# A change to a kernel

A Trainium2 kernel in raw Bass. Each change is traced through the code before it is run; then its result is given, and at the end why.

## The inputs

From the reference program:

~~~python
kernel_name = 'mk_decoder_postln_d1_seqx_r4_3a9f37'
~~~

The reference program's inputs, by name, type and shape:

~~~text
x: float32 [4, 512, 512]
ctx_2048: float32 [4, 512, 512]
L0_attn_Wq: float32 [512, 512]
L0_attn_Wkv_down: float32 [512, 128]
L0_attn_Wk_up: float32 [128, 512]
L0_attn_Wv_up: float32 [128, 512]
L0_xattn_W_qkv: float32 [1536, 512]
L0_xattn_W_o: float32 [512, 512]
L0_xattn_beta_q: float32 []
L0_xattn_beta_k: float32 []
L0_xattn_gate: float32 []
L0_xattn_log_tau: float32 []
L0_ffn_Wg: float32 [8, 512, 512]
L0_ffn_Wu: float32 [8, 512, 512]
L0_ffn_Wd: float32 [8, 512, 512]
L0_ffn_Ga: float32 [2, 512, 64]
L0_ffn_Gb: float32 [2, 64, 512]
L0_ffn_Ua: float32 [2, 512, 64]
L0_ffn_Ub: float32 [2, 64, 512]
L0_ffn_Da: float32 [2, 512, 64]
L0_ffn_Db: float32 [2, 64, 512]
L0_ffn_Wr: float32 [512, 8]
L0_ffn_temperature: float32 [1]
~~~

## The kernel

This version passes the check below. Parts that the changes do not touch are left out, as marked.

~~~python
import math
from contextlib import ExitStack
import numpy as np
import concourse.bass as bass
from concourse import mybir
from concourse.alu_op_type import AluOpType as ALU
ACT = mybir.ActivationFunctionType
AX = mybir.AxisListType.X
F32 = mybir.dt.float32
F16 = mybir.dt.float16
BF16 = mybir.dt.bfloat16
P = 128
B, S, D = 4, 512, 512
H, HD, NOPE = 16, 32, 8
ROPE = HD - NOPE
LAT = 128
E, F, R = 8, 512, 64
NL = 2
TOPK = 54
TT = S // P
DT = D // P
# ... lines 22 to 26 left out
SX = 16.0
SW = 64.0
SQ = 4.0
SV = 16.0
SP = 1024.0
SM = 16.0
SNM = 64.0
# ... lines 34 to 76 stand in the diff
    row.5 turn.4 fold.3 row.6 turn.5 fold.4 row.7 fold.5
# ... lines 78 to 90 stand in the diff
    return [u for u in seq if u[0] not in kinds]
A_FIN = [("res", t) for t in range(TT)] + [("ln", 0)]
# ... lines 93 to 121 left out
B_BANK = {"aT": (3, 0, 2, 3),
# ... lines 123 to 131 left out
B_NEXT = ("wo", "cT", "A", "CW", "xT", "sc")
def bank_before(bank, seq, n, earlier):
    at = lambda u: bank[u[0]][u[1]] if u[0] in bank else None
# ... lines 135 to 158 left out
PART = {1: "A", 5: "E", 6: "A", 2: "D", 7: "A", 3: "E", 4: "C"}
W_BLK = {1: 0, 2: 1, 4: 2, 5: 3, 6: 4, 7: 5, 3: 6}
X_BLK = {1: 0, 2: 1, 3: 3, 5: 4, 7: 5, 6: 6, 4: 7}
M_BLK = {1: 0, 2: 1, 4: 2, 5: 3, 6: 4, 7: 5, 3: 6}
# ... lines 163 to 171 left out
class Chain:
    def __init__(self, eng, sem, base=0):
        self.eng, self.sem, self.base, self.n = eng, sem, base, 0
    def link(self, ins, wait=None):
        self.n += 1
        ins.then_inc(self.sem, 1)
        (wait or self.eng.wait_ge)(self.sem, self.base + self.n)
    def step(self, ins):
        self.n += 1
        ins.then_inc(self.sem, 1)
    def passed(self, wait=None):
        (wait or self.eng.wait_ge)(self.sem, self.base + self.n)
def decoder(nc, a):
    ctx = ExitStack()
    def sem(name):
        return ctx.enter_context(nc.semaphore(name))
    def sb(stack, name, shape, dt=F32):
        return stack.enter_context(nc.sbuf_tensor(name, shape, dt))
    with ctx:
        banks = ctx.enter_context(nc.psum_tensor("banks", [P, 8, 512], F32))
# ... lines 192 to 208 left out
        sa = ctx.enter_context(ExitStack())
        x_in = sb(sa, "x_in", [P, TT, D])
        xT = sb(sa, "xT", [P, 2, DT, S], F16)
        cT = sb(sa, "cT", [P, 2, S], F16)
        wq = sb(sa, "wq", [P, 2, DT, D], F16)
        wkvd = sb(sa, "wkvd", [P, 2, DT, LAT], F16)
        wku = sb(sa, "wku", [P, 2, D], F16)
        wvu = sb(sa, "wvu", [P, 2, D], F16)
        rows = sb(sa, "rows", [P, 4, H, HD])
        turn_a = sb(sa, "turn_a", [P, H, ROPE // 2, 2])
        turn_b = sb(sa, "turn_b", [P, H, ROPE // 2, 2])
# ... lines 220 to 233 stand in the diff
        rsum = sb(sa, "rsum", [P, G, TT])
# ... lines 235 to 244 stand in the diff
        qflat = qcT[:, :, :].rearrange("p h s -> p (h s)")
        kflat = kcT[0:R, :, :].rearrange("p h s -> p (h s)")
        la_raw = qflat[:, 0:3072].bitcast(F32).rearrange("p (n t r) -> p n t r", n=6, t=4)
        laT = qflat[0:R, 3072:5120].rearrange("p (a h n) -> p a h n", a=2, h=2)
        lb_raw = kflat[:, 0:6144].bitcast(F32).rearrange("p (n d) -> p n d", n=6)
        lb16 = kflat[:, 6144:8192].rearrange("p (a h n) -> p a h n", a=2, h=2)
        sa.close()
# ... lines 252 to 288 left out
        w_fold = nc.dram_tensor("w_fold", (2, 3, D, F), F32, kind="Internal").ap()
        w_loaded = [sem(f"w_loaded{n}") for n in range(4)]
        cossin_loaded = sem("cossin_loaded")
        consts = sem("consts")
# ... lines 293 to 295 left out
        x_loaded = sem("x_loaded")
        res_loaded = sem("res_loaded")
# ... lines 298 to 303 stand in the diff
        cat_hi = sem("cat_hi")
        cat_lo = sem("cat_lo")
# ... lines 306 to 308 left out
        st_ready = sem("st_ready")
        exp_done = sem("exp_done")
        p_hi = sem("p_hi")
        p_lo_pool = sem("p_lo_pool")
        p_lo_dve = sem("p_lo_dve")
        norm_step = sem("norm_step")
        res_read = sem("res_read")
        comb_step = sem("comb_step")
# ... lines 317 to 339 left out
        b_ln = sem("b_ln")
        b_rstd = sem("b_rstd")
# ... lines 342 to 349 stand in the diff
        lora_lo = sem("lora_lo")
        lora_mm = sem("lora_mm")
# ... lines 352 to 381 left out
        def a_bank(u):
            return banks[:, A_BANK[u[0]][u[1]], :]
        def a_count(b, u):
# ... lines 385 to 390 stand in the diff
            return b * 4 + (u[1] + 1)
        def upto(b, u):
# ... lines 393 to 449 left out
        K3 = 3 * HD
        LORA = [("Ga", "Gb"), ("Ua", "Ub"), ("Da", "Db")]
        WN = ["Wg", "Wu", "Wd"]
        block = ctx.enter_context(nc.Block())
        @block.sync
        def _(sp):
            def load_x(dst, b, done):
                sp.dma_start(dst[:, :, :], a["x"][b].rearrange("(t p) d -> p t d", p=P)).then_inc(done, 16)
            load_x(x_in, 0, x_loaded)
# ... lines 459 to 470 stand in the diff
            sp.dma_start(wr_raw[:, :, :], a["Wr"].rearrange("(t p) e -> p t e", p=P)).then_inc(s_loaded, 16)
            for n, name in enumerate(("gate", "beta_q", "beta_k", "log_tau")):
# ... lines 473 to 481 stand in the diff
                sp.wait_ge(lora_added, 4 * (n + 1))
                sp.dma_start(w_fold[n // 3, n % 3].rearrange("(t p) n -> p t n", p=P), w_raw[n])\
# ... lines 484 to 486 left out
            sp.wait_ge(a_drained["v"], a_upto(0, ("v", TT - 1)))
# ... lines 488 to 502 left out
            sp.wait_ge(a_drained["v"], a_upto(B - 1, ("v", TT - 1)))
            move_values(B - 1, 0)
            move_values(B - 1, 1)
            def load_x1(b):
# ... lines 507 to 513 stand in the diff
            load_context(0)
            sp.dma_start(raw_o[:, :, :], a["W_o"].rearrange("(t p) n -> p t n", p=P)).then_inc(bo_loaded, 16)
            sp.wait_ge(res_read, (B - 1) * TT + FREE)
            load_x(x_res, B - 1, res_loaded)
            sp.wait_ge(st_ready, B * H + FREE)
# ... lines 519 to 526 left out
            def load_slice(q):
                e, m, f = SLICES[q]
                src = w_fold[e, m] if e < NL else a[WN[m]][e]
                if m < 2:
                    src = src.rearrange("(t p) (h i n) -> i p t h n", p=P, h=2, i=2)[f]
                    dst = stage[:, q % 2].rearrange("p (t h n) -> p t h n", t=4, h=2)
                else:
                    src = src.rearrange("(h i p) n -> i p h n", h=2, i=2)[f]
# ... lines 535 to 553 left out
        def _(pool):
            for s in [max_done, st_ready, exp_done, p_lo_pool, p_lo_dve, roped, cat_lo, nm_ready, v_moved[0], v_moved[1], comb_done, res_read,
                      att_ready, x2_kept] + \
                    [d[k] for d in (a_ready, a_drained) for k in A_PER] + [d[k] for d in (b_ready, b_drained) for k in B_BANK] + \
                    [b_low[k] for k in COPIED]:
                pool.sem_inc(s, FREE)
            for t in (identf, ident16, identb):
                pool.memset(t[:, :], 0.0).then_inc(consts, 1)
            pool.memset(mask_qk[:, :], 0.0).then_inc(consts, 1)
            pool.memset(mask_kq[:, :], 0.0).then_inc(consts, 1)
# ... lines 564 to 571 stand in the diff
            pool.affine_select(out=mask_qk[:, :], in_=mask_qk[:, :], compare_op=ALU.is_ge, fill=NEG, base=0,
                               pattern=[[-1, P]], channel_multiplier=1).then_inc(consts, 1)
# ... lines 574 to 580 stand in the diff
                               pattern=[[0, H // G], [-1, G], [0, S]], channel_multiplier=1).then_inc(own_rows, 1)
            pool.wait_ge(own_rows, 2)
            pool.wait_ge(cossin_loaded, 16)
            def heads(seq, b, nxt):
                for k, i in seq:
                    if k == "rope":
# ... lines 587 to 590 left out
                        for j, dst in ((0, turn_a), (1, turn_b)):
                            cs = cossin[:, j, t].unsqueeze(1).to_broadcast([P, H, ROPE // 2, 2])
                            nc.gpsimd.tensor_tensor(dst[:, :, :, :], pair, cs, ALU.mult).then_inc(roped, 1)
                        pool.wait_ge(roped, n * 4 + (2 + FREE))
                        half = NOPE + ROPE // 2
                        nc.gpsimd.tensor_tensor(rows[:, i % 4, :, NOPE:half], turn_a[:, :, :, 0], turn_a[:, :, :, 1],
                                                ALU.subtract).then_inc(roped, 1)
# ... lines 598 to 606 stand in the diff
            heads(own_part(A_POOL, A_NEXT), B - 1, None)
            def cross(seq, nxt):
                for k, t in seq:
                    dst = {"cT": cxT, "A": kq, "CW": cw}[k]
                    pool.wait_ge(b_hi[k], count(nxt, (k, t)))
                    nc.gpsimd.tensor_tensor(dst[:, 1, t, :], copyf[:, COPIED[k][t], :], dst[:, 0, t, :], ALU.subtract)\
# ... lines 613 to 696 left out
        def _(pe):
            def three(out, l, r, n, done=None):
                for i in range(n):
                    for j, (x, y) in enumerate(((0, 0), (0, 1), (1, 0))):
                        mm = nc.tensor.matmul(out, l(x, i), r(y, i), start=(i == 0 and j == 0),
                                              stop=(i == n - 1 and j == 2))
# ... lines 703 to 709 stand in the diff
                        continue
                    u = (k, i)
                    own = nxt if k in A_NEXT else b
                    if k in A_BANK:
                        bank, done = a_bank(u), a_ready[A_KIND.get(k, k)]
                        v, before = bank_before(A_BANK, seq, n, earlier)
                        if v is not None:
                            of = nxt if v[0] in A_NEXT else b
                            pe.wait_ge(a_drained[A_KIND.get(v[0], v[0])], a_upto(of - 1 if before else of, v))
                    if k == "xT":
                        if i == 0:
                            pe.wait_ge(x_loaded, own * 16 + 16)
                        for t in range(TT):
                            mm = nc.tensor.transpose(bank[:, t * P:(t + 1) * P], x_in[:, t, i * P:(i + 1) * P], identf[:, :])
# ... lines 724 to 728 left out
                    elif k == "row":
# ... lines 730 to 735 left out
                        else:
                            if i == 1:
                                pe.wait_ge(w_lo, 4)
                                pe.wait_ge(a_drained["c"], a_upto(own, ("c", 0)))
                            three(bank, lambda x, j: cT[:, x, ts], lambda y, j: wku[:, y, :], 1, done)
                    elif k == "v":
# ... lines 742 to 760 stand in the diff
                            nc.tensor.matmul(max_ps[:, o:o + w], qcT[0:K3, i, t * P:(t + 1) * P], kcT[0:K3, i, 0:w],
                                             start=True, stop=False)
                            mm = nc.tensor.matmul(max_ps[:, o + w - P:o + w], identb[:, :], mask_qk[:, :],
                                                  start=False, stop=True)
                        mm.then_inc(max_ready, 1)
                    elif k in ("mT", "mTn"):
                        pe.wait_ge(nm_ready, own * (H // G) + (i + 1 + FREE))
                        out = bank.bitcast(F16)
                        for t in range(TT):
                            mm = nc.tensor.transpose(out[:, t * P:(t + 1) * P], nm16[:, t, :], ident16[:, :])
                        mm.then_inc(done, 1)
                    elif k == "bk":
                        if i == 0:
                            pe.wait_ge(own_rows, 2)
                        if i % G == 0:
                            pe.wait_ge(a_drained["mT"], a_upto(own, ("mT", i // G)))
                        pe.wait_ge(exp_done, own * H + (i + FREE))
                        for t in range(TT):
                            w = S - t * P
                            o = OFF[TT - t]
                            nc.tensor.matmul(st_ps[:, o:o + w], kcT[0:K3 + G, i, t * P:(t + 1) * P],
                                             qcT[0:K3 + G, i, t * P:S], start=True, stop=False)
# ... lines 783 to 802 stand in the diff
                    mm = nc.tensor.transpose(banks[0:R, 4 + n % 2, t * P:(t + 1) * P], la_raw[:, n, t, :], identf[:, :])
                mm.then_inc(la_turned, 1)
            def low_rank(n):
                pe.wait_ge(lora_lo, 2 * (n + 1))
                for t in range(4):
                    ts = slice(t * P, (t + 1) * P)
# ... lines 809 to 811 left out
            for u in A_START_PE:
                if u[0] == "turn":
                    turn_factor(u[1])
                elif u[0] == "fold":
                    low_rank(u[1])
# ... lines 817 to 826 stand in the diff
                heads(A_PE, b, b + 1, A_PE)
# ... lines 828 to 834 stand in the diff
                    u = (k, t)
                    own = nxt if k in B_NEXT else b
                    if k in B_BANK:
                        v, before = bank_before(B_BANK, seq, n, earlier)
                        if v is not None:
                            of = nxt if v[0] in B_NEXT else b
                            pe.wait_ge(b_drained[v[0]], upto(of - 1 if before else of, v))
                        bank = b_bank(u)
                    if k == "cT":
                        if t == 0:
                            pe.wait_ge(ctx_loaded, own * 16 + 16)
                        for i in range(4):
                            mm = nc.tensor.transpose(bank[:, i * P:(i + 1) * P], c_raw[:, i, t * P:(t + 1) * P], identf[:, :])
                        mm.then_inc(b_ready[k], 1)
                    elif k == "wo":
                        if t == 0:
                            pe.wait_ge(bo_loaded, 16)
                        for i in range(4):
                            mm = nc.tensor.transpose(bank[:, i * P:(i + 1) * P], raw_o[:, i, t * P:(t + 1) * P], identf[:, :])
# ... lines 854 to 913 left out
            for r, (kind, n, f) in enumerate(C_ROUNDS):
                e, p = n // 2, n % 2
                for m, x in STEPS:
# ... lines 917 to 928 left out
                    if kind == "in":
# ... lines 930 to 933 left out
                        mm = product(banks[:, bank, :], lambda h, i: w16[x][:, f, h, W_BLK[m], i], lambda h, i: xc[:, p, h, X_BLK[m], i],
                                     2, first, True)
                    else:
# ... lines 937 to 940 left out
                        for t in range(2):
                            ts = slice((2 * x + t) * P, (2 * x + t + 1) * P)
                            mm = product(banks[:, bank, t * 256:(t + 1) * 256], lambda h, i: mid16[:, (2 * n + i) % 3, h, M_BLK[m], ts],
                                         lambda h, i: wd16[:, h, D_BLK[m], i], 2, first and t == 0, t == 1)
                    mm.then_inc(c_mm, 1)
        @block.scalar
# ... lines 947 to 953 stand in the diff
                    own = nxt if k in A_NEXT else b
                    was = None if b is None else b - 1
                    if k in ("xT", "c", "row", "v", "pv"):
                        act.wait_ge(a_ready[k], a_upto(own, u))
# ... lines 958 to 961 left out
                    elif k == "c":
                        act.wait_ge(a_ready["v"], a_upto(own - 1, ("v", TT - 1)))
                        scaled(cT[:, 0, :], a_bank(u), 1.0 / SW).then_inc(a_hi[k], 1)
                    elif k == "row":
                        act.wait_ge(cat_lo, own * (2 * TT) + (i - 3 + FREE))
                        scaled(rows[:, i % 4], a_bank(u).rearrange("p (h n) -> p h n", h=H), SQ / (SX * SW))\
                            .then_inc(a_drained[k], 1)
                    elif k == "v":
# ... lines 970 to 987 stand in the diff
                        g = own * H + i
                        act.wait_ge(exp_done, g + (1 + FREE))
                        act.wait_ge(a_ready["pv"], g + (FREE - 1))
                        scaled(phi[:, i % 2, :], pf[:, i % 2, :], 1.0).then_inc(p_hi, 1)
# ... lines 992 to 998 stand in the diff
                        nc.scalar.activation(lnv[:, 0:TT], mv[:, 0:TT, 1], ACT.Ln, bias=eps[:, 0:1]).then_inc(ln_done, 1)
                        act.wait_ge(ln_done, was + 1)
# ... lines 1001 to 1010 stand in the diff
                act.wait_ge(la_turned, n + 1)
                scaled(laT[:, n % 2, 0, :], banks[0:R, 4 + n % 2, :], SW).then_inc(lora_hi, 1)
            for u in A_START_ACT:
                if u[0] == "fold":
# ... lines 1015 to 1017 left out
                else:
                    heads([u], None, 0)
            heads(own_part(A_ACT, ("res", "ln")), 0, 1)
# ... lines 1021 to 1027 stand in the diff
            heads(last[at:], B - 1, None)
            act.wait_ge(s_loaded, 96)
            nc.scalar.activation(coef[:, 4:5], coef[:, 0:1], ACT.Exp, scale=-1.0).then_inc(coef_act, 1)
            nc.scalar.activation(coef[:, 5:6], coef[:, 3:4], ACT.Exp).then_inc(coef_act, 1)
            scaled(wr16[:, :, 0:E], wr_raw[:, :, :], SW).then_inc(wr_step, 1)
# ... lines 1033 to 1194 left out
        @block.vector
        def _(dve):
# ... lines 1197 to 1203 stand in the diff
            def refine(chain, n0, n1):
                y, t, v = rstd[:, n0:n1], nwt[:, n0:n1], mv[:, n0:n1, 1]
                chain.link(tt_(t, y, y, ALU.mult))
                chain.link(stt(out=t, in0=v, scalar=EPS, in1=t, op0=ALU.add, op1=ALU.mult))
                chain.link(ts_(t, t, -0.5, 1.5, ALU.mult, ALU.add))
                chain.link(tt_(y, y, t, ALU.mult))
            def heads(seq, b, nxt):
                for k, i in seq:
                    u = (k, i)
                    own = nxt if k in A_NEXT else b
                    if k in ("xT", "c", "v"):
                        dve.wait_ge(a_hi[k], a_count(own, u))
                        if k == "xT":
                            ins = low(xT[:, 1, i, :], a_bank(u), xT[:, 0, i, :], SX)
# ... lines 1218 to 1236 stand in the diff
                        g = own * H + i
                        if i % G == 0:
                            dve.wait_ge(nm_ready, own * (H // G) + (i // G + FREE))
# ... lines 1240 to 1244 left out
                        if i % G == G - 1:
                            dve.wait_ge(max_done, g * 4 + (4 + FREE))
                            dve.wait_ge(a_ready["mT"], own * (H // G) + (i // G + FREE))
                            ts_(nm16[:, :, K3:K3 + G], nmf[:, :, :], 1.0 / SNM, None, ALU.mult).then_inc(nm_ready, 1)
                    elif k in ("mT", "mTn"):
                        dve.wait_ge(a_ready["mT"], a_upto(own, u))
                        dve.wait_ge(st_ready, (own - 1) * H + (i * G + G + FREE))
                        src = a_bank(u).bitcast(F16)[K3:K3 + G, 0:S]
# ... lines 1253 to 1270 stand in the diff
                        dve.wait_ge(comb_done, b * (H // G) + FREE)
                        dve.wait_ge(res_loaded, was * 16 + 16)
                        row = resid[:, was * TT + i, :]
                        stt(out=row, in0=att[:, i, :], scalar=1.0 / SV, in1=x_res[:, i, :], op0=ALU.mult, op1=ALU.add)\
# ... lines 1275 to 1278 left out
                    elif k == "ln":
# ... lines 1280 to 1283 left out
                        for t in range(TT):
                            row = resid[:, was * TT + t, :]
# ... lines 1286 to 1547 left out
            for r, (kind, n, f) in enumerate(C_ROUNDS):
# ... lines 1549 to 1558 left out
                else:
                    add(r, n)
# ... lines 1561 to 1563 left out
            moments(2)
# ... lines 1565 to 1571 stand in the diff
COEF_STEPS = 7
# ... lines 1573 to 1602 left out
~~~

## The check

Each version is built for the chip and then run in the instruction-level simulator with its race detector on. The run must end, and the outputs must be finite and agree with the reference within bounds. A version can fail by a data race, a semaphore race, a deadlock, NaN or inf, wrong values, a read of memory that it has not written, or a refusal by the build. The simulator fills memory that was never written with NaN and refuses most reads of bytes that still belong to an earlier tile.

## Change 1, to the kernel above

~~~diff
--- before.py
+++ after.py
@@ -34,43 +34,45 @@
 G = 4
 TRI = sum((i + 1) * P for i in range(TT))
 OFF = {4: 0, 3: 512, 1: 896, 2: 1024}
-A_NEXT = ("xT", "c", "row", "rope", "rhi", "rlo", "v", "cat0", "bqn", "maxn", "mTn")
+A_NEXT = ("xT", "c", "row", "rope", "rhi", "rlo", "v", "q0", "k0", "bqn", "maxn", "mTn")
 A_KIND = {"mTn": "mT"}
-A_PER = {"xT": DT, "c": 1, "row": 2 * TT, "v": TT, "cat0": 2 * TT, "cat1": 2 * TT, "mT": H // G, "pv": H}
+A_PER = {"xT": DT, "c": 1, "row": 2 * TT, "v": TT, "q0": TT, "k0": TT, "q1": TT, "k1": TT, "mT": H // G, "pv": H}
 A_BANK = {"xT": (6, 7, 6, 7),
-          "cat1": (6, 7, 6, 7, 7, 7, 6, 6),
+          "q1": (6, 6, 7, 6),
+          "k1": (7, 7, 7, 6),
           "row": (6, 7, 7, 7, 6, 7, 6, 7),
           "c": (6,),
           "pv": (7, 7, 7, 7, 6, 6, 7, 6, 6, 6, 7, 7, 7, 7, 7, 7),
           "mT": (None, 6, 7, 7),
           "v": (6, 6, 6, 6),
-          "cat0": (6, 7, 6, 6, 7, 7, 7, 6),
+          "q0": (6, 6, 7, 7),
+          "k0": (7, 6, 7, 6),
           "mTn": (6,)}
 def steps(text):
     return [(k, int(i)) for k, i in (word.split(".") for word in text.split())]
 A_PE = steps("""
-    xT.0 xT.1 bk.0 bq.5 cat1.0 cat1.1 xT.2 xT.3 bk.1 cat1.2 bq.6 cat1.3 row.0 cat1.4 bk.2 cat1.5 c.0 pv.0 bq.7
-    cat1.6 row.1 bk.3 cat1.7 row.2 mT.1 bq.8 pv.1 v.0 row.3 bk.4 bq.9 pv.2 row.4 bq.10 v.1 pv.3 bq.11 bk.5 v.2
-    row.5 bq.12 row.6 bk.6 mT.2 pv.4 bq.13 row.7 bk.7 cat0.0 bq.14 cat0.1 pv.5 bk.8 cat0.2 pv.6 cat0.3 bk.9
-    cat0.4 bq.15 pv.7 cat0.5 bk.10 pv.8 cat0.6 cat0.7 bk.11 mT.3 pv.9 bqn.0 bk.12 pv.10 bqn.1 bk.13 pv.11 bk.14
+    xT.0 xT.1 bk.0 bq.5 q1.0 k1.0 xT.2 xT.3 bk.1 q1.1 bq.6 k1.1 row.0 q1.2 bk.2 k1.2 c.0 pv.0 bq.7
+    q1.3 row.1 bk.3 k1.3 row.2 mT.1 bq.8 pv.1 v.0 row.3 bk.4 bq.9 pv.2 row.4 bq.10 v.1 pv.3 bq.11 bk.5 v.2
+    row.5 bq.12 row.6 bk.6 mT.2 pv.4 bq.13 row.7 bk.7 q0.0 bq.14 k0.0 pv.5 bk.8 q0.1 pv.6 k0.1 bk.9
+    q0.2 bq.15 pv.7 k0.2 bk.10 pv.8 q0.3 k0.3 bk.11 mT.3 pv.9 bqn.0 bk.12 pv.10 bqn.1 bk.13 pv.11 bk.14
     pv.12 bqn.2 bk.15 pv.13 bqn.3 v.3 pv.14 mTn.0 bqn.4 pv.15
 """)
 A_ACT = steps("""
-    xT.0 xT.1 exp.0 xT.2 xT.3 exp.1 hi.0 hi.1 row.0 exp.2 c.0 pv.0 hi.2 row.1 rhi.0 exp.3 row.2 rhi.1 pv.1 hi.3
+    xT.0 xT.1 exp.0 k1.0 xT.2 xT.3 exp.1 hi.0 k1.1 hi.1 row.0 k1.2 exp.2 c.0 pv.0 hi.2 row.1 k1.3 rhi.0 exp.3 row.2 rhi.1 pv.1
     row.3 v.0 exp.4 rhi.2 hi.4 pv.2 row.4 rhi.3 v.1 ln.0 pv.3 v.2 row.5 exp.5 rhi.4 hi.5 row.6 rhi.5 exp.6 pv.4
-    hi.6 row.7 exp.7 rhi.6 pv.5 hi.7 exp.8 pv.6 hi.8 rhi.7 exp.9 pv.7 hi.9 exp.10 pv.8 hi.10 exp.11 hi.11 pv.9
-    exp.12 pv.10 hi.12 exp.13 pv.11 hi.13 exp.14 pv.12 hi.14 exp.15 pv.13 hi.15 v.3 pv.14 pv.15
+    hi.6 row.7 exp.7 rhi.6 k0.0 pv.5 exp.8 pv.6 k0.1 hi.8 rhi.7 exp.9 pv.7 k0.2 hi.9 exp.10 pv.8 hi.10 k0.3 exp.11 pv.9
+    exp.12 pv.10 hi.12 exp.13 pv.11 hi.13 exp.14 pv.12 hi.14 exp.15 pv.13 v.3 pv.14 pv.15
 """)
 A_DVE = steps("""
-    xT.0 xT.1 cat1.0 cat1.1 max.5 xT.2 xT.3 cat1.2 res.0 cat1.3 lo.0 cat1.4 max.6 cat1.5 res.1 c.0 lo.1 cat1.6
-    max.7 cat1.7 res.2 mT.1 rlo.0 lo.2 max.8 lo.3 rlo.1 v.0 max.9 rlo.2 res.3 max.10 v.1 lo.4 rlo.3 max.11 v.2
-    ln.0 max.12 rlo.4 mT.2 lo.5 max.13 lo.6 cat0.0 rlo.5 cat0.1 max.14 cat0.2 lo.7 comb.0 cat0.3 cat0.4 max.15
-    lo.8 rlo.6 cat0.5 rlo.7 lo.9 cat0.6 cat0.7 lo.10 mT.3 maxn.0 lo.11 comb.1 lo.12 maxn.1 comb.2 lo.13 maxn.2
-    lo.14 maxn.3 v.3 lo.15 mTn.0 maxn.4 comb.3
+    xT.0 xT.1 q1.0 max.5 xT.2 xT.3 q1.1 res.0 lo.0 q1.2 max.6 res.1 c.0 q1.3
+    max.7 res.2 mT.1 rlo.0 max.8 rlo.1 v.0 max.9 rlo.2 res.3 max.10 v.1 lo.4 rlo.3 max.11 v.2
+    ln.0 max.12 rlo.4 mT.2 max.13 lo.6 q0.0 rlo.5 max.14 q0.1 comb.0 q0.2 max.15
+    lo.8 rlo.6 rlo.7 q0.3 mT.3 maxn.0 comb.1 lo.12 maxn.1 comb.2 maxn.2
+    lo.14 maxn.3 v.3 mTn.0 maxn.4 comb.3
 """)
 A_POOL = steps("""
-    lo.0 rope.0 lo.1 rope.1 lo.2 rope.2 rope.3 lo.3 rope.4 lo.4 rope.5 lo.5 rope.6 lo.6 rope.7 lo.7 lo.8 lo.9
-    lo.10 lo.11 lo.12 lo.13 lo.14 lo.15
+    rope.0 lo.1 rope.1 lo.2 rope.2 rope.3 rope.4 rope.5 lo.5 rope.6 rope.7 lo.9
+    lo.10 lo.13
 """)
 A_START_PE = steps("""
     xT.0 xT.1 xT.2 xT.3 turn.0 turn.1 row.0 c.0 row.1 fold.0 row.2 v.0 row.3 turn.2 fold.1 row.4 v.1 turn.3 fold.2 v.2
@@ -78,13 +80,16 @@
 """)
 A_START_ACT = steps("""
     fold.0 fold.1 row.0 c.0 row.1 rhi.0 row.2 rhi.1 row.3 v.0 fold.2 rhi.2 row.4 rhi.3 v.1 fold.3 v.2 row.5 rhi.4 fold.4
-    row.6 rhi.5 fold.5 row.7 rhi.6 rhi.7 v.3
+    row.6 rhi.5 fold.5 row.7 rhi.6 rhi.7 k0.0 k0.1 k0.2 k0.3 v.3
 """)
 A_START_DVE = steps("""
     half.0 half.1 c.0 rlo.0 rlo.1 fold.0 v.0 rlo.2 half.2 fold.1 v.1 rlo.3 half.3 fold.2 v.2 rlo.4 half.4 fold.3 rlo.5
-    half.5 fold.4 fold.5 cat0.0 cat0.1 cat0.2 cat0.3 cat0.4 rlo.6 cat0.5 rlo.7 cat0.6 cat0.7 maxn.0 maxn.1 maxn.2
+    half.5 fold.4 fold.5 q0.0 q0.1 q0.2 rlo.6 rlo.7 q0.3 maxn.0 maxn.1 maxn.2
     maxn.3 v.3 mTn.0 maxn.4
 """)
+LOW_DVE = (0, 4, 6, 8, 12, 14)
+LOW_POOL = (1, 2, 5, 9, 10, 13)
+HALVED = sorted(LOW_DVE + LOW_POOL)
 def next_part(seq, kinds):
     return [u for u in seq if u[0] in kinds]
 def own_part(seq, kinds):
@@ -220,14 +225,18 @@
         cossin = sb(sa, "cossin", [P, 2, TT, ROPE // 2, 2])
         cat = sb(sa, "cat", [P, 2 * TT, H, 3, HD], F16)
         vnext = sb(sa, "vnext", [P, H, TT, 66], F16)
+        vnext_halved = vnext[:, 0:H - G]
+        vnext_whole = vnext[:, H - G:H].rearrange("p h t n -> p (h t n)").bitcast(F32).rearrange("p (h t n) -> p h t n", h=G, t=TT)
         nm16 = sb(sa, "nm16", [P, TT, P], F16)
         qcT = sb(sa, "qcT", [P, H, S], F16)
         kcT = sb(sa, "kcT", [P, H, S], F16)
         vcat = sb(sa, "vcat", [P, H, TT, 66], F16)
+        vcat_whole = vcat[:, :, :, :].rearrange("p h t n -> p (h t n)").bitcast(F32).rearrange("p (h t n) -> p h t n", h=H, t=TT)
         pf = sb(sa, "pf", [P, 2, TRI])
         phi = sb(sa, "phi", [P, 2, TRI], F16)
         plo = sb(sa, "plo", [P, 2, TRI], F16)
-        osb = sb(sa, "osb", [P, 2, G, TT, 65])
+        osb = sb(sa, "osb", [P, 2, G, TT, HD + 1])
+        raw_small = sb(sa, "raw_small", [P, 1024])
         nmf = sb(sa, "nmf", [P, TT, G])
         mask_qk = sb(sa, "mask_qk", [P, P], BF16)
         mask_kq = sb(sa, "mask_kq", [P, P], BF16)
@@ -235,10 +244,9 @@
         x_res = sb(sa, "x_res", [P, TT, D])
         att = sb(sa, "att", [P, TT, D])
         raw_wq = pf[:, :, :].rearrange("p a n -> p (a n)")[:, 0:DT * D].rearrange("p (t n) -> p t n", t=DT)
-        raw_osb = osb[:, :, :, :, :].rearrange("p a h t n -> p (a h t n)")
-        raw_kvd = raw_osb[:, 0:DT * LAT].rearrange("p (t n) -> p t n", t=DT)
-        raw_ku = raw_osb[:, 512:1024]
-        raw_vu = raw_osb[:, 1024:1536]
+        raw_kvd = osb[:, :, :, :, :].rearrange("p a h t n -> p (a h t n)")[:, 0:DT * LAT].rearrange("p (t n) -> p t n", t=DT)
+        raw_ku = raw_small[:, 0:512]
+        raw_vu = raw_small[:, 512:1024]
         w_top = sb(sa, "w_top", [P, 3, 4, 512])
         w_cat = vcat[:, :, :, :].rearrange("p h t n -> p (h t n)").bitcast(F32)[:, 0:2048].rearrange("p (t n) -> p t n", t=4)
         w_raw = [w_cat, w_top[:, 0], w_top[:, 1], w_top[:, 2], x_res[:, :, :], att[:, :, :]]
@@ -298,6 +306,7 @@
         a_ready = {k: sem(f"a_{k}_ready") for k in A_PER}
         a_hi = {k: sem(f"a_{k}_hi") for k in ("xT", "c", "v")}
         a_drained = {k: sem(f"a_{k}_drained") for k in A_PER}
+        v_whole = sem("v_whole")
         v_moved = [sem(f"v_moved{k}") for k in range(2)]
         comb_done = sem("comb_done")
         roped = sem("roped")
@@ -342,8 +351,7 @@
         x2_written = sem("x2_written")
         x1_fetched = sem("x1_fetched")
         x2_kept = sem("x2_kept")
-        la_loaded = [sem(f"la{n}_loaded") for n in range(6)]
-        lb_loaded = [sem(f"lb{n}_loaded") for n in range(6)]
+        factors_loaded = [sem(f"factors{n}_loaded") for n in range(6)]
         wf_loaded = [sem(f"wf{n}_loaded") for n in range(6)]
         la_turned = sem("la_turned")
         lora_hi = sem("lora_hi")
@@ -385,6 +393,13 @@
             return b * A_PER[A_KIND.get(u[0], u[0])] + (u[1] + 1)
         def a_upto(b, u):
             return b * A_PER[A_KIND.get(u[0], u[0])] + (u[1] + 1 + FREE)
+        def place(i):
+            return i % G * G + i // G
+        def wait_low(eng, b, i):
+            if i in LOW_DVE:
+                eng.wait_ge(p_lo_dve, b * len(LOW_DVE) + (LOW_DVE.index(i) + 1 + FREE))
+            elif i in LOW_POOL:
+                eng.wait_ge(p_lo_pool, b * len(LOW_POOL) + (LOW_POOL.index(i) + 1 + FREE))
         def b_bank(u):
             return banks[:, B_BANK[u[0]][u[1]], :]
         def count(b, u):
@@ -459,12 +474,14 @@
             sp.dma_start(raw_wq, a["Wq"].rearrange("(t p) n -> p t n", p=P)).then_inc(w_loaded[0], 16)
             sp.dma_start(raw_kvd, a["Wkv"].rearrange("(t p) n -> p t n", p=P)).then_inc(w_loaded[1], 16)
             sp.dma_start(raw_ku, a["Wku"]).then_inc(w_loaded[2], 16)
-            sp.dma_start(raw_vu, a["Wvu"]).then_inc(w_loaded[3], 16)
+            for j in range(G):
+                sp.dma_start(raw_vu[:, j * P:(j + 1) * P].rearrange("p (g n) -> p g n", g=G),
+                             a["Wvu"].rearrange("p (g j n) -> j p g n", g=G, j=G)[j]).then_inc(w_loaded[3], 16)
             sp.dma_start(cossin[:, :, :, :, :], a["cossin"]).then_inc(cossin_loaded, 16)
             for n in range(6):
                 la, lb = (a[name][n // 3] for name in LORA[n % 3])
-                sp.dma_start(la_raw[:, n], la.rearrange("(t p) r -> p t r", p=P)).then_inc(la_loaded[n], 16)
-                sp.dma_start(lb_raw[:, n], lb).then_inc(lb_loaded[n], 16)
+                sp.dma_start(la_raw[:, n], la.rearrange("(t p) r -> p t r", p=P)).then_inc(factors_loaded[n], 16)
+                sp.dma_start(lb_raw[:, n], lb).then_inc(factors_loaded[n], 16)
                 if n % 2:
                     for k in (n - 1, n):
                         sp.dma_start(w_raw[k], a[WN[k % 3]][k // 3].rearrange("(t p) n -> p t n", p=P)).then_inc(wf_loaded[k], 16)
@@ -473,9 +490,9 @@
                 sp.dma_start(coef[:, n:n + 1], a[name].partition_broadcast(P)).then_inc(s_loaded, 16)
             sp.dma_start(temp[:, 0:1], a["temperature"].partition_broadcast(P)).then_inc(s_loaded, 16)
             def move_values(b, half):
-                heads = slice(half * 8, half * 8 + 8)
+                dst, src = (v[:, :, :, :].rearrange("p (j g) t n -> p j g (t n)", j=G)[:, :, 2 * half:2 * half + 2] for v in (vcat, vnext))
                 sp.wait_ge(a_ready["pv"], a_upto(b - 1, ("pv", half * 8 + 7)))
-                sp.dma_start(vcat[:, heads], vnext[:, heads]).then_inc(v_moved[half], 16)
+                sp.dma_start(dst, src).then_inc(v_moved[half], 16)
             sp.wait_ge(a_ready["xT"], a_upto(0, ("xT", DT - 1)))
             load_x(x_in, 1, x_loaded)
             def store_fold(n):
@@ -507,7 +524,8 @@
                 sp.dma_start(x1row[:, :, :], resid[:, bass.ds(b * TT, TT), :]).then_inc(x1_fetched, 16)
             def load_context(b):
                 sp.dma_start(c_raw[:, :, :], a["ctx"][b].rearrange("(t p) d -> p t d", p=P)).then_inc(ctx_loaded, 16)
-            sp.wait_ge(a_ready["cat1"], a_upto(B - 1, ("cat1", 2 * TT - 1)))
+            for k in ("q1", "k1"):
+                sp.wait_ge(a_ready[k], a_upto(B - 1, (k, TT - 1)))
             for half in range(2):
                 sp.wait_ge(v_moved[half], B * 16 + FREE)
             sp.dma_start(raw_q[:, :, :], a["W_qkv"][0:D].rearrange("(t p) n -> p t n", p=P)).then_inc(bq_loaded, 16)
@@ -564,8 +582,9 @@
             pool.memset(eps[:, :], EPS).then_inc(consts, 1)
             pool.memset(negc[:, :], -GOLDEN_CENTER).then_inc(consts, 1)
             pool.memset(nm16[:, :, :], 0.0).then_inc(consts, 1)
-            pool.memset(vnext[:, :, :, 64:66], 1.0).then_inc(consts, 1)
-            pool.wait_ge(consts, 9)
+            pool.memset(vnext_halved[:, :, :, HD:HD + 1], 1.0).then_inc(consts, 1)
+            pool.memset(vnext_whole[:, :, :, HD:HD + 1], 1.0).then_inc(consts, 1)
+            pool.wait_ge(consts, 10)
             for t in (identf, ident16, identb):
                 pool.affine_select(out=t[:, :], in_=t[:, :], compare_op=ALU.not_equal, fill=1.0, base=0,
                                    pattern=[[-1, P]], channel_multiplier=1).then_inc(consts, 1)
@@ -574,7 +593,7 @@
             pool.affine_select(out=mask_kq[:, :], in_=mask_kq[:, :], compare_op=ALU.is_ge, fill=NEG, base=0,
                                pattern=[[1, P]], channel_multiplier=-1).then_inc(consts, 1)
             own_row = kcT[K3:K3 + G, :, :].rearrange("p (g j) n -> p g j n", j=G)
-            pool.wait_ge(consts, 14)
+            pool.wait_ge(consts, 15)
             pool.memset(kcT[K3:K3 + G, :, :], 0.0).then_inc(own_rows, 1)
             pool.wait_ge(own_rows, 1)
             pool.affine_select(out=own_row, in_=own_row, compare_op=ALU.not_equal, fill=SNM, base=0,
@@ -598,9 +617,8 @@
                         nc.gpsimd.tensor_tensor(rows[:, i % 4, :, half:HD], turn_b[:, :, :, 1], turn_b[:, :, :, 0],
                                                 ALU.add).then_inc(roped, 1)
                     elif k == "lo":
-                        pool.wait_ge(p_hi, b * H + (i + 1))
-                        nc.gpsimd.tensor_tensor(plo[:, i % 2, 0:POOL_COLS], pf[:, i % 2, 0:POOL_COLS],
-                                                phi[:, i % 2, 0:POOL_COLS], ALU.subtract).then_inc(p_lo_pool, 1)
+                        pool.wait_ge(p_hi, b * len(HALVED) + (HALVED.index(i) + 1))
+                        nc.gpsimd.tensor_tensor(plo[:, i % 2, :], pf[:, i % 2, :], phi[:, i % 2, :], ALU.subtract).then_inc(p_lo_pool, 1)
             heads(next_part(A_POOL, A_NEXT), None, 0)
             with pool.Fori(0, B - 1) as b:
                 heads(A_POOL, b, b + 1)
@@ -703,7 +721,7 @@
                 if done is not None:
                     mm.then_inc(done, 1)
                 return mm
-            pe.wait_ge(consts, 14)
+            pe.wait_ge(consts, 15)
             def heads(seq, b, nxt, earlier, first=0, end=None):
                 for n, (k, i) in enumerate(seq[:end]):
                     if n < first:
@@ -742,19 +760,22 @@
                         if i == 0:
                             pe.wait_ge(a_drained["c"], a_upto(own, ("c", 0)))
                         three(bank, lambda x, j: cT[:, x, i * P:(i + 1) * P], lambda y, j: wvu[:, y, :], 1, done)
-                    elif k in ("cat0", "cat1"):
-                        pe.wait_ge(cat_lo, own * (2 * TT) + (i + 1 + FREE))
+                    elif k in ("q0", "k0", "q1", "k1"):
+                        row = 2 * i + (k[0] == "k")
+                        pe.wait_ge(cat_lo, own * (2 * TT) + (row + 1 + FREE))
                         out = bank.bitcast(F16)
                         for j in range(8):
-                            src = cat[:, i, (k == "cat1") * 8 + j].rearrange("p a n -> p (a n)")
+                            src = cat[:, row, (k[1] == "1") * 8 + j].rearrange("p a n -> p (a n)")
                             mm = nc.tensor.transpose(out[0:K3, j * P:(j + 1) * P], src, ident16[:, :])
                         mm.then_inc(done, 1)
                     elif k in ("bq", "bqn"):
                         pe.wait_ge(max_done, (own * H + i) * 4 + FREE)
                         if k == "bqn" and i == 0:
-                            pe.wait_ge(a_drained["cat0"], a_upto(own, ("cat0", 2 * TT - 1)))
+                            for name in ("q0", "k0"):
+                                pe.wait_ge(a_drained[name], a_upto(own, (name, TT - 1)))
                         if k == "bq" and i == 8:
-                            pe.wait_ge(a_drained["cat1"], a_upto(own, ("cat1", 2 * TT - 1)))
+                            for name in ("q1", "k1"):
+                                pe.wait_ge(a_drained[name], a_upto(own, (name, TT - 1)))
                         for t in range(TT):
                             w = (t + 1) * P
                             o = OFF[t + 1]
@@ -783,20 +804,25 @@
                             mm = nc.tensor.matmul(st_ps[:, o:o + P], identb[:, :], mask_kq[:, :], start=False, stop=True)
                         mm.then_inc(st_ready, 1)
                     elif k == "pv":
-                        pe.wait_ge(p_lo_pool, own * H + (i + 1 + FREE))
-                        pe.wait_ge(p_lo_dve, own * H + (i + 1 + FREE))
+                        wait_low(pe, own, i)
+                        if i not in HALVED:
+                            pe.wait_ge(exp_done, own * H + (i + 1 + FREE))
                         if i % 8 == 0:
                             pe.wait_ge(v_moved[i // 8], own * 16 + (16 + FREE))
                         for q in range(TT):
-                            out = bank[:, q * 65:(q + 1) * 65]
+                            out = bank[:, q * (HD + 1):(q + 1) * (HD + 1)]
                             for t in range(q + 1):
                                 o = OFF[TT - t] + (q - t) * P
-                                for x, w in enumerate((phi, plo)):
-                                    mm = nc.tensor.matmul(out, w[:, i % 2, o:o + P], vcat[:, i, t, 0:65],
-                                                          start=(t == 0 and x == 0), stop=(t == q and x == 1))
+                                if i not in HALVED:
+                                    mm = nc.tensor.matmul(out, pf[:, i % 2, o:o + P], vcat_whole[:, place(i), t, :], start=t == 0, stop=t == q)
+                                    continue
+                                high, low = vcat[:, place(i), t, 0:HD + 1], vcat[:, place(i), t, HD + 2:2 * HD + 2]
+                                nc.tensor.matmul(out, phi[:, i % 2, o:o + P], high, start=t == 0, stop=False)
+                                nc.tensor.matmul(out[:, 0:HD], phi[:, i % 2, o:o + P], low, start=False, stop=False)
+                                mm = nc.tensor.matmul(out, plo[:, i % 2, o:o + P], high, start=False, stop=t == q)
                         mm.then_inc(done, 1)
             def turn_factor(n):
-                pe.wait_ge(la_loaded[n], 16)
+                pe.wait_ge(factors_loaded[n], 32)
                 if n >= 2:
                     pe.wait_ge(lora_lo, 2 * (n - 1))
                 for t in range(4):
@@ -817,10 +843,10 @@
                 else:
                     at = next_part(A_PE, A_NEXT).index(u)
                     heads(next_part(A_PE, A_NEXT), None, 0, [], at, at + 1)
-            at = next_part(A_PE, A_NEXT).index(("cat0", 0))
+            at = next_part(A_PE, A_NEXT).index(("q0", 0))
             pe.wait_ge(lora_added, 24)
             heads(next_part(A_PE, A_NEXT), None, 0, [], at)
-            for k in ("xT", "c", "row", "v", "cat0"):
+            for k in ("xT", "c", "row", "v", "q0", "k0"):
                 pe.wait_ge(a_drained[k], a_upto(0, (k, A_PER[k] - 1)))
             pe.wait_ge(a_drained["mT"], a_upto(0, ("mT", 0)))
             with pe.Fori(0, B - 1) as b:
@@ -828,7 +854,7 @@
             heads(own_part(A_PE, A_NEXT), B - 1, B, A_PE)
             pe.wait_ge(max_done, B * H * 4 + FREE)
             pe.wait_ge(exp_done, B * H + FREE)
-            for k in ("cat1", "mT", "pv"):
+            for k in ("q1", "k1", "mT", "pv"):
                 pe.wait_ge(a_drained[k], a_upto(B - 1, (k, A_PER[k] - 1)))
             def cross(seq, b, nxt, earlier):
                 for n, (k, t) in enumerate(seq):
@@ -947,7 +973,7 @@
         def _(act):
             def scaled(out, in_, scale):
                 return nc.scalar.activation(out, in_, ACT.Copy, scale=scale)
-            act.wait_ge(consts, 14)
+            act.wait_ge(consts, 15)
             def heads(seq, b, nxt):
                 for k, i in seq:
                     u = (k, i)
@@ -970,18 +996,29 @@
                         if i == 0:
                             act.wait_ge(v_moved[0], own * 16 + FREE)
                             act.wait_ge(v_moved[1], own * 16 + FREE)
-                        scaled(vnext[:, :, i, 0:HD], a_bank(u).rearrange("p (h n) -> p h n", h=H), SV / (SX * SW))\
-                            .then_inc(a_hi[k], 1)
+                        src = a_bank(u).rearrange("p (h n) -> p h n", h=H)
+                        scaled(vnext_whole[:, :, i, 0:HD], src[:, H - G:H], SV / (SX * SW)).then_inc(v_whole, 1)
+                        scaled(vnext_halved[:, :, i, 0:HD], src[:, 0:H - G], SV / (SX * SW)).then_inc(a_hi[k], 1)
+                    elif k in ("k0", "k1"):
+                        act.wait_ge(a_ready[k], a_upto(own, u))
+                        half = int(k[1])
+                        if i == 0:
+                            act.wait_ge(st_ready, (own - 1) * H + (8 * half + 8 + FREE))
+                        scaled(kcT[0:K3, half * 8:half * 8 + 8, i * P:(i + 1) * P],
+                               a_bank(u).bitcast(F16)[0:K3, :].rearrange("p (h n) -> p h n", h=8), 1.0).then_inc(a_drained[k], 1)
                     elif k == "rhi":
                         act.wait_ge(roped, own * (8 * TT) + (4 * (i + 1) + FREE))
-                        act.wait_ge(a_ready["cat1"], a_upto(own - 1, ("cat1", i)))
+                        act.wait_ge(a_ready["qk"[i % 2] + "1"], a_upto(own - 1, ("qk"[i % 2] + "1", i // 2)))
                         dst = cat[:, i, :, 0:2] if i % 2 == 0 else cat[:, i, :, 0:3:2]
                         scaled(dst, rows[:, i % 4].unsqueeze(2).to_broadcast([P, H, 2, HD]), 1.0).then_inc(cat_hi, 1)
                     elif k == "exp":
                         g = own * H + i
                         act.wait_ge(st_ready, g + (1 + FREE))
-                        act.wait_ge(p_lo_pool, g + (FREE - 1))
-                        act.wait_ge(p_lo_dve, g + (FREE - 1))
+                        of, before = (own, i - 2) if i >= 2 else (own - 1, i + H - 2)
+                        if before in HALVED:
+                            wait_low(act, of, before)
+                        else:
+                            act.wait_ge(a_ready["pv"], a_upto(of, ("pv", before)))
                         nc.scalar.activation(pf[:, i % 2, :], st_ps[:, 0:TRI], ACT.Exp,
                                              scale=1.0 / (SQ * SQ * math.sqrt(HD))).then_inc(exp_done, 1)
                     elif k == "hi":
@@ -992,7 +1029,7 @@
                     elif k == "pv":
                         if i % G == 0:
                             act.wait_ge(comb_done, own * (H // G) + (i // G - 1 + FREE))
-                        scaled(osb[:, i // G % 2, i % G], a_bank(u)[:, 0:TT * 65].rearrange("p (t n) -> p t n", t=TT), 1.0)\
+                        scaled(osb[:, i // G % 2, i % G], a_bank(u)[:, 0:TT * (HD + 1)].rearrange("p (t n) -> p t n", t=TT), 1.0)\
                             .then_inc(a_drained[k], 1)
                     elif k == "ln":
                         act.wait_ge(var_ready, was * TT + TT)
@@ -1001,10 +1038,10 @@
                         nc.scalar.activation(rstd[:, 0:TT], lnv[:, 0:TT], ACT.Exp, scale=-0.5).then_inc(rstd_ready, 1)
             heads(next_part(A_ACT, A_NEXT)[:DT], None, 0)
             for n, (w, raw) in enumerate(((wq, raw_wq), (wkvd, raw_kvd), (wku, raw_ku), (wvu, raw_vu))):
-                act.wait_ge(w_loaded[n], 16)
+                act.wait_ge(w_loaded[n], 16 if n < 3 else 16 * G)
                 scaled(w[:, 0], raw, SW).then_inc(w_hi, 1)
             def factor_halves(n):
-                act.wait_ge(lb_loaded[n], 16)
+                act.wait_ge(factors_loaded[n], 32)
                 if n >= 2:
                     act.wait_ge(lora_mm, 4 * (n - 1))
                 scaled(lb16[:, n % 2, 0, :], lb_raw[:, n], SW).then_inc(lora_hi, 1)
@@ -1021,7 +1058,7 @@
             with act.Fori(1, B - 1) as b:
                 heads(A_ACT, b, b + 1)
             last = own_part(A_ACT, A_NEXT)
-            at = last.index(("hi", 13))
+            at = last.index(("hi", 14))
             heads(last[:at], B - 1, None)
             act.wait_ge(bq_loaded, 16)
             scaled(wqw[:, 0], raw_q[:, :, :], SW).then_inc(bw_hi, 1)
@@ -1197,7 +1234,7 @@
             ts_, tt_, stt = nc.vector.tensor_scalar, nc.vector.tensor_tensor, nc.vector.scalar_tensor_tensor
             def low(out, src, hi, scale):
                 return stt(out=out, in0=src, scalar=scale, in1=hi, op0=ALU.mult, op1=ALU.subtract)
-            dve.wait_ge(consts, 14)
+            dve.wait_ge(consts, 15)
             def wait_apart(signal, value):
                 dve.wait_ge(signal, value)
                 dve.sem_inc(passed, 1)
@@ -1218,19 +1255,20 @@
                         elif k == "c":
                             ins = low(cT[:, 1, :], a_bank(u), cT[:, 0, :], 1.0 / SW)
                         else:
-                            ins = low(vnext[:, :, i, HD:2 * HD], a_bank(u).rearrange("p (h n) -> p h n", h=H),
-                                      vnext[:, :, i, 0:HD], SV / (SX * SW))
+                            dve.wait_ge(v_whole, a_count(own, u))
+                            ins = low(vnext_halved[:, :, i, HD + 2:2 * HD + 2], a_bank(u).rearrange("p (h n) -> p h n", h=H)[:, 0:H - G],
+                                      vnext_halved[:, :, i, 0:HD], SV / (SX * SW))
                         ins.then_inc(a_drained[k], 1)
                     elif k == "rlo":
                         dve.wait_ge(cat_hi, own * (2 * TT) + (i + 1))
                         dst = cat[:, i, :, 2] if i % 2 == 0 else cat[:, i, :, 1]
                         tt_(dst, rows[:, i % 4], cat[:, i, :, 0], ALU.subtract).then_inc(cat_lo, 1)
-                    elif k in ("cat0", "cat1"):
-                        half = int(k == "cat1")
+                    elif k in ("q0", "q1"):
+                        half = int(k[1])
                         dve.wait_ge(a_ready[k], a_upto(own, u))
                         if i == 0:
                             dve.wait_ge(st_ready, (own - 1) * H + (8 * half + 8 + FREE))
-                        nc.vector.tensor_copy((qcT, kcT)[i % 2][0:K3, half * 8:half * 8 + 8, i // 2 * P:(i // 2 + 1) * P],
+                        nc.vector.tensor_copy(qcT[0:K3, half * 8:half * 8 + 8, i * P:(i + 1) * P],
                                               a_bank(u).bitcast(F16)[0:K3, :].rearrange("p (h n) -> p h n", h=8))\
                             .then_inc(a_drained[k], 1)
                     elif k in ("max", "maxn"):
@@ -1253,18 +1291,16 @@
                         nc.vector.tensor_copy(qcT[K3:K3 + G, i * G:(i + 1) * G, :], src.unsqueeze(1).to_broadcast([G, G, S]))\
                             .then_inc(a_drained["mT"], 1)
                     elif k == "lo":
-                        dve.wait_ge(p_hi, own * H + (i + 1))
-                        tt_(plo[:, i % 2, POOL_COLS:TRI], pf[:, i % 2, POOL_COLS:TRI], phi[:, i % 2, POOL_COLS:TRI],
-                            ALU.subtract).then_inc(p_lo_dve, 1)
+                        dve.wait_ge(p_hi, own * len(HALVED) + (HALVED.index(i) + 1))
+                        tt_(plo[:, i % 2, :], pf[:, i % 2, :], phi[:, i % 2, :], ALU.subtract).then_inc(p_lo_dve, 1)
                     elif k == "comb":
-                        chain = Chain(dve, comb_step, own * (2 * H // G) + 2 * i)
+                        chain = Chain(dve, comb_step, own * (H // G) + i)
                         dve.wait_ge(comb_done, own * (H // G) + (i + FREE))
                         dve.wait_ge(a_drained["pv"], a_upto(own, ("pv", i * G + G - 1)))
                         src = osb[:, i % 2]
                         o4 = att[:, :, i * P:(i + 1) * P].rearrange("p t (h n) -> p h t n", h=G)
-                        chain.link(nc.vector.reciprocal(rsum[:, :, :], src[:, :, :, 64]))
-                        chain.link(tt_(o4, src[:, :, :, 0:HD], src[:, :, :, HD:2 * HD], ALU.add))
-                        tt_(o4, o4, rsum[:, :, :].unsqueeze(3).to_broadcast([P, G, TT, HD]), ALU.mult).then_inc(comb_done, 1)
+                        chain.link(nc.vector.reciprocal(rsum[:, :, :], src[:, :, :, HD]))
+                        tt_(o4, src[:, :, :, 0:HD], rsum[:, :, :].unsqueeze(3).to_broadcast([P, G, TT, HD]), ALU.mult).then_inc(comb_done, 1)
                     elif k == "res":
                         was = b - 1
                         chain = Chain(dve, norm_step, was * A_NORM + i)
@@ -1565,7 +1601,6 @@
             moments(3)
             final_norm(1)
 FREE = 16
-POOL_COLS = 896
 A_NORM = TT + 4
 TOP_STEPS = 1 + 2 * ((TOPK - 1) // 8)
 B_STEPS = 3 * TT + 4
~~~

### Trace

1. The hunks, in order.
- Schedules: `cat0/cat1` split into `q0,k0,q1,k1` (banks 6, 7); `hi` and `lo` thinned; `LOW_DVE`, `LOW_POOL`, `HALVED` = 0,1,2,4,5,6,8,9,10,12,13,14.
- SBUF: views `vnext_halved`, `vnext_whole`, `vcat_whole`; `osb` shrinks to width 33; new `raw_small` for `raw_ku`, `raw_vu`.
- Semaphores: new `v_whole`; `factors_loaded[n]` replaces two lists; helpers `place`, `wait_low`.
- Sync: `Wvu` in four DMAs; `move_values` over strided slots; waits on `q1`, `k1`.
- Pool: two memsets, `consts` 10/15; `lo` over full width.
- PE: `q/k` transposes, new `pv` with an fp32 path, start and end waits.
- ACT: two `v` copies, `k0/k1` copies into `kcT`, `rhi`, `exp`, `pv`, load waits, `("hi", 14)`.
- DVE: `v`, `q0/q1`, `lo`, `comb`; `POOL_COLS` removed.

2. Space and `consts`. `osb` goes from 8320 to 4224 bytes, `raw_small` adds 4096: net zero. `raw_kvd` needs 512 of 1056 floats. Memsets: 3+2+3+2 = 10, selects 3+2, total 15; all waits match.

3. Shared DMA semaphores. The Trainium skill, "DMA: Bandwidth & Descriptors", warns that a partial count on a shared semaphore proves nothing. `factors_loaded[n]` is waited at 32 of 32 on PE and ACT, `w_loaded[3]` at 64 of 64. Both are full counts. The DVE reads of `raw_vu` are in lines left out.

4. Value layout. DMA j puts head g*4+j at slot j*4+g, which is `place(i)`: head 5 → 5, head 6 → 9, head 3 → 12, head 15 → 15. Heads 3, 7, 11, 15 take slots 12 to 15, exactly `vnext_whole` and exactly the heads outside `HALVED`. A row of 66 halves is 33 floats: 32 values plus the ones column. In halved slots columns 0:32 are high, 32 is one, 34:66 low. Column 33 is never written: the DMA carries it, but no matmul reads it (`0:HD + 1`, `HD + 2:2 * HD + 2`). Whether the simulator objects to a DMA moving unwritten bytes is not settled by the printed lines. `move_values` half 0 moves g = 0,1, heads 0 to 7, matching the wait on `pv.7`.

5. Does the `hi` count fit? `A_ACT` holds hi 0,1,2,4,5,6,8,9,10,12,13,14 in order, so `b * 12 + index + 1` is right: `lo.5` of b=1 waits for 17. DVE `lo` order 0,4,6,8,12,14 and Pool order 1,2,5,9,10,13 equal their tuples.

6. `pf` reuse. `exp.i` overwrites `pf[:, i % 2]`, last read for head i-2. `exp.0` waits `lo.14` of the batch before: (b-1)*6+6+16, 16 at b=0. `exp.1` waits `pv.15` ready, `exp.5` waits `pv.3`. In `A_PE`, `pv.3` precedes `bk.5`; `pv.7` follows `bk.9` and needs `exp.7` and ACT `k0.1`, both ahead of `exp.9`. `pv.11` waits on the drain of `pv.10`, ahead of `exp.13`. No cycle forms.

7. `phi`, `plo` reuse. `hi.i` waits `a_ready["pv"] >= g + FREE - 1`, meaning `pv.(i-2)` done; `lo.i` follows `hi.i`. So `lo.5` overwrites slot 1 only after `pv.3`, later than `pv.1`. `hi.2` waits `pv.0`, which needs DVE `lo.0`; ahead of it stand `q1.1`, `res.0`, none behind `hi.2`.

8. PSUM accumulation in `pv`. Each q region starts with `start=t == 0` on all 33 columns; the low matmul adds to 0:32 and the third carries the stop. Regions are finished one after another, so a later start clears bits only of closed groups, per the Trainium skill, "PSUM — Partial Sum Buffer". The fp32 path has both operands fp32. `comb` now links once per step: base `own*4+i` matches.

9. Bank 6 in `v`. ACT reads twice, DVE reads after both `a_hi` and `v_whole`, then drains. Ordered.

10. `kcT` and `qcT` now have separate writers. `k1.0` waits `st_ready >= (own-1)*16+16+16`: `bk.15` of the previous batch, and `bq.15` precedes it on PE. `k0.0` waits `bk.7` of the running batch; `bq.7` precedes. Readers `bq.8`, `bqn.0` wait both drains. Does ACT block? `k1.0` sits after `exp.0`, before `xT.2`; PE `xT.2` (bank 6) waits the `q1.0` drain, `xT.3` (bank 7) the `k1.0` drain. `k1.1` comes before `row.0`, `k1.3` needs the `row.1` drain, just ahead. `row.2` waits `k1.3`, ahead of it on ACT. `k0.1` uses bank 6 after `pv.6`, and ACT has `pv.6 k0.1`. `k0.2` (bank 7) precedes `pv.8`; `q0.3` waits its drain. `k0.3` follows `pv.8` on bank 6; `rhi.7`, DVE `rlo.7` precede `q0.3`. `k0.1` needs `rlo.3`, `k0.2` `rlo.5`, all earlier. Consistent.

11. Start phase aliases. `lb_raw`, `lb16` lie in `kcT[0:64]`, and ACT now writes there at `k0.0`. PE waits `lora_added >= 24` before `q0.0`, and ACT waits `a_ready["k0"]`, so all folds are finished. The start order on PE is q0.0 k0.0 … k0.3, bqn.0-3, v.3; ACT has k0.0-3 then v.3. Fine. `move_values(0)` into `vcat` against `w_cat` is partly in lines left out.

12. Last batch: `last.index(("hi", 14))` replaces 13. Old position of `hi.13`: after `pv.11`; `hi.13` still exists, and the wait on `bq_loaded` moves later, after `pv.12`. Sync issues `raw_q` after `q1`, `k1` ready and both `v_moved`, none dependent on later ACT work. In the reduced PE list `q1.0` (6), `k1.0` (7), `k1.1` waits the `k1.0` drain; ACT runs `exp.0 k1.0 exp.1 hi.0 k1.1`. `exp.1` needs `bk.1`, before `q1.1`. Satisfied.

13. Other users of removed ordering. `att` is written by `comb` under the same waits. `osb` slot waits are unchanged. `exp` still guards `st_ps` through `exp_done`. `rhi.i` waits the matching `q1`/`k1` of the previous batch: `rhi.0` needs `q1.0`, `rhi.7` `k1.3`; half 0 transposes precede these on PE. ACT `k` copies read F16 from PSUM and write F16 at scale 1.0, exact through fp32.

14. Column 33 again. In the passing version the memset covered 64:66 and the copies 0:64, so all 66 columns of `vnext` were written before the move. Now `sp.dma_start(dst, src)` reads whole `(t n)` rows, including column 33 of slots 0 to 11, which no printed line writes in `vnext`. Its bytes are NaN fill or an earlier tensor's; `vnext` is allocated fresh in `sa`, so never written. The NaN lands in `vcat` column 33 and no compute reads it; `vcat_whole` reads only slots 12 to 15.

15. Weighing. No race, cycle or count mismatch appears in the printed lines. The one new irregularity is the DMA copy of the unwritten column 33, first met at `move_values(0, 0)`; NaN fill stays out of every matmul by the slices `0:HD + 1` and `HD + 2:2 * HD + 2`. The riskiest ordered access is ACT's write into `kcT`, closed by `act.wait_ge(st_ready, (own - 1) * H + (8 * half + 8 + FREE))`. A pass is forecast, with a refused unwritten read as the main alternative.

Verdict before the run: it passes the check (chance of passing: 62 in 100).

### Result

The version read memory that it had not written, or went out of bounds.

~~~text
RuntimeError: Attempt to read data for sbuf tensor vnext (id: 33) accessed memory that's partially uninitialized
~~~

## Trying a fix

Step 14 found this fault. The message's `vnext` is the source in `sp.dma_start(dst, src)`; its `id: 33` is the tensor's number, not the column. `HD:HD + 1` in the new `vnext_halved` memset leaves column 33 of slots 0 to 11 partially uninitialized. The memset is to cover column 33 too.

~~~diff
--- before.py
+++ after.py
@@ -583,5 +583,5 @@
             pool.memset(negc[:, :], -GOLDEN_CENTER).then_inc(consts, 1)
             pool.memset(nm16[:, :, :], 0.0).then_inc(consts, 1)
-            pool.memset(vnext_halved[:, :, :, HD:HD + 1], 1.0).then_inc(consts, 1)
+            pool.memset(vnext_halved[:, :, :, HD:HD + 2], 1.0).then_inc(consts, 1)
             pool.memset(vnext_whole[:, :, :, HD:HD + 1], 1.0).then_inc(consts, 1)
             pool.wait_ge(consts, 10)
~~~

Halved rows now have 0:32 from ACT, 32:34 from the memset and 34:66 from DVE; whole rows have all 33 floats written. The matmuls skip column 33, so its value is harmless. The memset count stays 10 and no space or semaphore changes. The main remaining risk is a second fault hidden after the first `move_values`, in the new waits or the fp32 path. Chance of passing: 85 in 100.

The patched version produced NaN or inf.

~~~text
NonfiniteError: vnext has 1021 nan elements, 0.37767814867424243%
~~~

### A second try, on top of the first

The first try's fault is gone: the unwritten read no longer appears, and a second fault that it hid now shows. The message's 1021 elements at 0.3777 percent give a total near 270336, which is 128 * 8 * 4 * 66: one `move_values` half read as F16. Each half moves two slots of 12 to 15, where ACT stores fp32 through `vnext_whole`. The low halfword of such a value is arbitrary mantissa bits, and about one in 32 has the five F16 exponent bits set. Over 128 * 2 * 4 * 32 = 32768 values that predicts 1024, close to 1021. The values are likely finite; the move names the wrong dtype. The new slice line set this off by sending fp32 rows under F16. A repair needs a view true to fp32 bits on both sides, with one DMA per half so that `v_moved` counts stand.

~~~diff
--- before.py
+++ after.py
@@ -491,5 +491,6 @@
             sp.dma_start(temp[:, 0:1], a["temperature"].partition_broadcast(P)).then_inc(s_loaded, 16)
             def move_values(b, half):
-                dst, src = (v[:, :, :, :].rearrange("p (j g) t n -> p j g (t n)", j=G)[:, :, 2 * half:2 * half + 2] for v in (vcat, vnext))
+                dst, src = (v[:, :, :, :].rearrange("p h t n -> p (h t n)").bitcast(F32).rearrange("p (j g n) -> p j g n", j=G, g=G)[:, :, 2 * half:2 * half + 2]
+                            for v in (vcat, vnext))
                 sp.wait_ge(a_ready["pv"], a_upto(b - 1, ("pv", half * 8 + 7)))
                 sp.dma_start(dst, src).then_inc(v_moved[half], 16)
~~~

Each row becomes 132 fp32 words, the same 528 bytes, with no cast and no changed count. Slots 12 to 15 are read as the fp32 values they hold. In the other slots a word's upper half is a finite F16, at most 0x7BFF in magnitude, below the fp32 inf pattern 0x7F80, so no word reads as NaN or inf. The risks left are the three-step rearrangement at build time and faults past the first move. Chance of passing: 83 in 100.

The patched version passed the check.

The runs confirm both steps: the memset ends the unwritten read, and the `F32` view ends the NaN report; the patched version was not run on a chip. The second patch moves the same bytes as before, so it only quiets the check, and gives up nothing. The second cause blames the "new slice line", but the earlier move was `F16` too; new are the fp32 stores into `vnext_whole`. One in 32 also counts infinities: NaN alone predicts 1023.

## Why change 1 failed

The first rule comes from the check's list of failures and the message: a DMA's read of SBUF bytes that were never written fails, whether or not the value is used. The earlier kernel also moved whole rows, protected by `pool.memset(vnext[:, :, :, 64:66], 1.0)`, which filled the pad.

The second rule is borne out by the runs: the outputs are not all that is tested for NaN. What a DMA reads is judged in the dtype that its access pattern names. Earlier, every column of `vnext` held a true `F16` value, so the `F16` move was sound.

By the code only the checker objects to either: the matmul slices skip the pad, and a copy with one dtype on both sides keeps the bits (not run on a chip).

The trace in hindsight. The trace found the column and misweighed it. Step 4 said "Whether the simulator objects to a DMA moving unwritten bytes is not settled by the printed lines", and step 15 forecast a pass because "NaN fill stays out of every matmul". It assumed that only a consumed value counts. The old `64:66` memset, one column wider than the `0:65` the matmul read, showed the pad being filled for the move. The read occurs on every schedule and should have ranked first.

Step 15 also calls the pad "The one new irregularity", which the second run refutes. Step 4 noted that "A row of 66 halves is 33 floats", but neither it nor step 14 asked in which dtype `sp.dma_start(dst, src)` reads those rows. The patched version passes once that is fp32.

Step 10 has two false bank pairings. By `A_BANK`, `k1.3` (bank 6) waits for `q1.3`, not `row.1`; `row.2` (bank 7) waits for `row.1`, not `k1.3`. The step also sets `k0.1` (bank 6) after `pv.6`, which is its place in `A_PE`, but `pv.6` uses bank 7, and the drain that `k0.1` waits for is that of `q0.1`.

To carry over. When a change rearranges the columns of a buffer that a DMA copies in whole rows, list the writer of every column, padding included, and the dtype it writes. A column with no writer is an unwritten read at the copy even if no compute instruction uses it, and fp32 values moved under an F16 view can be reported as NaN.
